# A change to a kernel

A Trainium2 kernel in raw Bass. Each change is traced through the code before it is run; then its result is given, and at the end why.

## The inputs

From the reference program:

~~~python
kernel_name = 'mk_adj_preln_d1_adj_512_c73bf2'
_drawn_inputs = setup_inputs
def setup_inputs(seed: int = 0):
    np.random.seed(seed)
    _w = jnp.asarray
    def _rec_inputs():
        import jax
        import jax.numpy as jnp
        _gk = jax.random.key(seed)
        x = -0.0002928 + 1 * jax.random.normal(jax.random.fold_in(_gk, 1), (16, 1024, 512), jnp.float32)
        _w = (1.0 + jnp.arange(1024, dtype=jnp.float32)) ** -0.5
        _w = _w / _w.mean()
        _pij = jnp.clip(0.0078125 * _w[:, None] * _w[None, :], 0.0, 1.0)
        _a = jax.random.uniform(jax.random.fold_in(_gk, 2), (1024, 1024)) < _pij
        _a = jnp.logical_or(_a, jnp.eye(1024, dtype=bool))
        _af = _a.astype(jnp.float32)
        adj = _af
        return x, adj
    x, adj = _rec_inputs()
    def _L0_gnn_setup():
        import jax, jax.numpy as jnp
        import numpy as np
        B, N, D = (4, 2048, 512)
        H, HD = (8, 64)
        key = jax.random.key(seed)
        ks = jax.random.split(key, 6)
        x = jax.random.normal(ks[0], (B, N, D), dtype=jnp.float32)
        adj = (jax.random.uniform(ks[1], (N, N)) < 0.1).astype(jnp.float32)
        adj = jnp.maximum(adj, jnp.eye(N, dtype=jnp.float32))
        s = 0.02
        Wq = jax.random.normal(ks[2], (D, H * HD), dtype=jnp.float32) * s
        Wk = jax.random.normal(ks[3], (D, H * HD), dtype=jnp.float32) * s
        Wv = jax.random.normal(ks[4], (D, H * HD), dtype=jnp.float32) * s
        bq = jnp.zeros((H * HD,), dtype=jnp.float32)
        bk = jnp.zeros((H * HD,), dtype=jnp.float32)
        bv = jnp.zeros((H * HD,), dtype=jnp.float32)
        return {'x': x, 'adj': adj, 'Wq': Wq, 'bq': bq, 'Wk': Wk, 'bk': bk, 'Wv': Wv, 'bv': bv}
    _L0_gnn_all = _L0_gnn_setup()
    _L0_gnn_in = {k: v for k, v in _L0_gnn_all.items() if k in ('Wq', 'bq', 'Wk', 'bk', 'Wv', 'bv', )}
    del _L0_gnn_all
    return {
        "x": x,
        "adj": adj,
        "L0_gnn_Wq": _L0_gnn_in["Wq"],
        "L0_gnn_bq": _L0_gnn_in["bq"],
        "L0_gnn_Wk": _L0_gnn_in["Wk"],
        "L0_gnn_bk": _L0_gnn_in["bk"],
        "L0_gnn_Wv": _L0_gnn_in["Wv"],
        "L0_gnn_bv": _L0_gnn_in["bv"],
    }
def setup_inputs(seed=0):
    import zlib
    import numpy as np
    out = dict(_drawn_inputs(seed))
    spreads = {'L0_gnn_bq': (0.0, 0.8), 'L0_gnn_bk': (0.0, 0.8), 'L0_gnn_bv': (0.0, 0.1)}
    factors = {'L0_gnn_Wq': 7.476, 'L0_gnn_Wk': 6.99}
    for name, (base, spread) in spreads.items():
        noise = np.random.default_rng([zlib.crc32(name.encode()), seed]).standard_normal(out[name].shape)
        drawn = base * np.exp(spread * noise) if base else spread * noise
        out[name] = jnp.asarray(drawn.astype(out[name].dtype))
    for name, factor in factors.items():
        out[name] = (out[name] * factor).astype(out[name].dtype)
    return out
~~~

## The kernel

This version passes the check below. Parts that the changes do not touch are left out, as marked.

~~~python
from contextlib import ExitStack
import numpy as np
import concourse.bass as bass
from concourse import mybir
F32 = mybir.dt.float32
F32R = mybir.dt.float32r
BF16 = mybir.dt.bfloat16
ALU = mybir.AluOpType
ACT = mybir.ActivationFunctionType
AX = mybir.AxisListType
P = 128
B, N, D, H = 16, 1024, 512, 8
HD = D // H
C = D // P
NB = N // P
PAIRS = H // 2
GROUPS = 2 * H
GB = NB // 2
UNITS = GROUPS * NB
SBLOCKS = H * NB
SCALE = float(HD) ** -0.5
EPS = 1e-5
MASKED = 1.0e9
HALF = N // 2
RING = 8
LEAD = 5
LAG = 2
QK_SLOTS = ((4, 6), (8, 9), (12, 14), (16, 17))
QK_START = {32 * p + s: (p, k) for p in range(PAIRS) for k, (s, _) in enumerate(QK_SLOTS)}
QK_AT = {32 * p + s: (p, k) for p in range(PAIRS) for k, (_, s) in enumerate(QK_SLOTS)}
HT_SLOTS = (83, 84, 86, 88, 92, 94, 96, 103)
HT_AT = {s: t for t, s in enumerate(HT_SLOTS)}
STATS_AT = {s - 4: t for t, s in enumerate(HT_SLOTS)}
V_FROM = UNITS - 6
V_AT = {V_FROM + j: (1, j) for j in range(6)} | {0: (0, 6), 1: (0, 7)}
V_SPLIT_AT = {s + 1: v for s, v in V_AT.items() if s + 1 < UNITS} | {0: (0, 5)}
XLN = 3
XLN_USES = [len(range(r, NB, XLN)) for r in range(XLN)]
def some(n):
    return not (isinstance(n, int) and n <= 0)
def adj_preln_kernel(nc, x, adj, Wq, bq, Wk, bk, Wv, bv, out):
    with ExitStack() as ctx:
        def sb(name, shape, dt=F32):
            return ctx.enter_context(nc.sbuf_tensor(name, shape, dt))
        def sem(name):
            return ctx.enter_context(nc.semaphore(name))
        wqk_dram = nc.dram_tensor("wqk_split", [PAIRS, P, 2 * C * 2 * P], F32, kind="Internal").ap()
        probs = sb("probs", [P, RING, N])
        mask = sb("mask", [P, NB, N], BF16)
        hT = sb("hT", [P, 2, C, N], F32R)
        vs = sb("vs", [P, NB, H, 2 * HD], F32R)
# ... lines 52 to 57 left out
        wv = sb("wv", [P, 2, C, D], F32R)
        wqk = sb("wqk", [P, 2, C, 2, P], F32R)
        pT = sb("pT", [P, 2, 2, GB * P], F32R)
        oT = sb("oT", [P, GB * P])
        xres = sb("xres", [P, 2, NB, P])
        xln = sb("xln", [P, XLN, D])
        proj = sb("proj", [P, HALF])
        vb = sb("vb", [P, D])
        bv_all = sb("bv_all", [P, D])
        bqk = sb("bqk", [P, 2, PAIRS])
        ident = sb("ident", [P, P])
        yparts = sb("yparts", [P, GB, 2, HD])
        y = sb("y", [P, GB, HD])
        negmax = sb("negmax", [P, RING])
        rowsum = sb("rowsum", [P, 2 * RING])
        rinv = sb("rinv", [P, 2, GB])
        bn = sb("bn", [P, XLN, nc.vector.BN_STATS_DIM])
        mv = sb("mv", [P, XLN, 2])
        rstd = sb("rstd", [P, XLN])
        negmean = sb("negmean", [P, XLN])
        minus_half = sb("minus_half", [P, 1])
        stage = probs[:, 0:6, :].rearrange("p a n -> p (a n)").rearrange(
            "p (w c n) -> p w c n", w=3, c=C)
        wqk_stage = vs[:, :, :, :].rearrange("p a h d -> p (a h d)").rearrange(
            "p (r w c l n) -> p r w c l n", r=PAIRS, w=2, c=C, l=2)
        S = ctx.enter_context(nc.psum_tensor("S", [P, 2, N], F32))
        T = ctx.enter_context(nc.psum_tensor("T", [P, 2, GB * P], F32))
        O = ctx.enter_context(nc.psum_tensor("O", [P, GB * P], F32))
        misc = ctx.enter_context(nc.psum_tensor("misc", [P, D], F32))
        w_in, adj_in, b_in = sem("w_in"), sem("adj_in"), sem("b_in")
        wv_split, wqk_split, wqk_stored = sem("wv_split"), sem("wqk_split"), sem("wqk_stored")
        w_hi, w_used = sem("w_hi"), sem("w_used")
        mask_made, mask_zero, consts, ident_zero = sem("mask_made"), sem("mask_zero"), sem("consts"), sem("ident_zero")
        bias_made = sem("bias_made")
        wqk_in = sem("wqk_in")
        xln_in = [sem(f"xln_in{r}") for r in range(XLN)]
        xres_in = [sem(f"xres_in{r}") for r in range(2)]
        stored = [sem(f"stored{r}") for r in range(2)]
        bn_done, mv_done, ln_part, ln_done = sem("bn_done"), sem("mv_done"), sem("ln_part"), sem("ln_done")
        h_turned, h_hi, h_lo = sem("h_turned"), sem("h_hi"), sem("h_lo")
        qk_mm, qk_evac, qk_ready = sem("qk_mm"), sem("qk_evac"), sem("qk_ready")
        qk_high, k_own, k_natural = sem("qk_high"), sem("k_own"), sem("k_natural")
        v_mm, v_biased, v_hi, v_ready = sem("v_mm"), sem("v_biased"), sem("v_hi"), sem("v_ready")
# ... lines 101 to 103 left out
        o_copied, o_turned, y_summed, y_scaled, y_added = (
            sem("o_copied"), sem("o_turned"), sem("y_summed"), sem("y_scaled"), sem("y_added"))
        dve_passed, gp_passed, sp_passed = sem("dve_passed"), sem("gp_passed"), sem("sp_passed")
        block = ctx.enter_context(nc.Block())
        def qk_buffers(pair, second):
            if not second:
                return qA[:, :], k1A[:, :], k2A[:, :]
            r = pair % 2
            return qB[:, r, :], k1B[:, r, :], k2B[:, r, :]
        def before(b, slot, is_y, last):
            uses = []
            for s in range(slot + 1):
                if s in V_AT and not (last and s >= V_FROM):
# ... lines 117 to 120 left out
                    uses.append((s, False, qk_evac, 4 * (PAIRS * b + p + 1) + k + 1))
                if s in HT_AT and not last:
                    uses.append((s, False, h_lo, NB * (b + 1) + HT_AT[s] + 1))
                if s % NB == LAG:
                    uses.append((s, True, y_copied, GROUPS * b + s // NB))
            at = [n for n, use in enumerate(uses) if use[:2] == (slot, is_y)][0]
            if at == 0:
                return v_biased, NB * b + 6
            return uses[at - 1][2:]
        @block.sync
        def _(sp):
            def load_xln(b, t):
                sp.sem_inc(sp_passed)
                sp.dma_start(xln[:, t % XLN, :], x[b, t * P:(t + 1) * P, :]).then_inc(xln_in[t % XLN], 16)
            def load_xres(b, p):
                sp.sem_inc(sp_passed)
                src = x[b].rearrange("(i t) c -> t i c", t=P)[:, :, p * P:(p + 1) * P]
                sp.dma_start(xres[:, p % 2], src).then_inc(xres_in[p % 2], 16)
            def load_wqk(p):
                sp.dma_start(wqk[:].rearrange("p w c l n -> p (w c l n)").bitcast(F32),
                             wqk_dram[p]).then_inc(wqk_in, 16)
            def store(b, p):
                sp.sem_inc(sp_passed)
                dst = out[b].rearrange("(i t) c -> t i c", t=P)[:, :, p * P:(p + 1) * P]
                sp.dma_start(dst, xres[:, p % 2]).then_inc(stored[p % 2], 16)
            for t in range(XLN):
                sp.dma_start(xln[:, t, :], x[0, t * P:(t + 1) * P, :]).then_inc(xln_in[t], 16)
            for w, src in enumerate((Wq, Wk, Wv)):
                sp.dma_start(stage[:, w], src.rearrange("(c p) n -> p c n", p=P)).then_inc(w_in, 16)
            for w, src in enumerate((bq, bk)):
                sp.dma_start(bqk[:, w, :], src.rearrange("(r p) -> p r", p=P),
                             allow_slow_non_contiguous=True).then_inc(b_in, 16)
            sp.dma_start(bv_all[:], bv.partition_broadcast(P)).then_inc(b_in, 16)
            sp.wait_ge(wqk_split, 4)
            sp.dma_start(wqk_dram.rearrange("r p n -> p r n"),
                         wqk_stage.rearrange("p r w c l n -> p r (w c l n)").bitcast(F32)).then_inc(wqk_stored, 16)
            sp.wait_ge(w_used, 1)
            sp.dma_start(probs[:, :, :], adj.rearrange("(i p) n -> p i n", p=P)).then_inc(adj_in, 16)
            sp.wait_ge(wqk_stored, 16)
            load_wqk(0)
            for t in range(XLN, NB):
                sp.wait_ge(h_turned, t - XLN + 1)
                load_xln(0, t)
            for p in range(2):
                load_xres(0, p)
            sp.wait_ge(qk_mm, 4)
            load_wqk(1)
            def body(b, first=False, last=False):
                for p in range(PAIRS):
                    if not (first and p == 0):
# ... lines 171 to 184 left out
                        load_wqk((p + 2) % PAIRS)
                    if last:
                        continue
                    if p == 1:
                        sp.wait_ge(h_turned, NB * (b + 1))
                        for t in range(XLN):
                            load_xln(b + 1, t)
                    if p == 2:
# ... lines 193 to 204 left out
        def _(gp):
            gp.memset(ident[:], 0.0).then_inc(ident_zero, 1)
            gp.memset(minus_half[:], -0.5).then_inc(ident_zero, 1)
            gp.wait_ge(ident_zero, 2)
            gp.affine_select(out=ident[:], in_=ident[:], compare_op=ALU.not_equal, fill=1.0, base=0,
                             pattern=[[-1, P]], channel_multiplier=1).then_inc(consts, 1)
            def normalise(b, t):
                r, n = t % XLN, NB * b + t
                gp.wait_ge(mv_done, n + 1)
                gp.sem_inc(gp_passed)
                gp.tensor_scalar(rstd[:, r:r + 1], mv[:, r, 1:2], EPS, None, ALU.add).then_inc(ln_part, 1)
                gp.tensor_scalar(negmean[:, r:r + 1], mv[:, r, 0:1], -1.0, None, ALU.mult).then_inc(ln_part, 1)
                gp.wait_ge(ln_part, 3 * n + 2)
                gp.tensor_tensor(rstd[:, r:r + 1], rstd[:, r:r + 1], minus_half[:], ALU.pow).then_inc(ln_part, 1)
                gp.wait_ge(ln_part, 3 * n + 3)
                gp.sem_inc(gp_passed)
                gp.tensor_scalar(xln[:, r, :], xln[:, r, :], negmean[:, r:r + 1], rstd[:, r:r + 1],
                                 ALU.add, ALU.mult).then_inc(ln_done, 1)
            def split_v(b, j):
                gp.wait_ge(v_hi, NB * b + j + 1)
                v3 = vs[:, j, :, :].bitcast(F32)
                gp.tensor_tensor(vs[:, j, :, HD:], vb[:].rearrange("p (h d) -> p h d", h=H),
                                 v3[:, :, :HD], ALU.subtract).then_inc(v_ready, 1)
            def k_low(b, p, k):
# ... lines 229 to 231 left out
                for second in range(2):
                    _, k1, k2 = qk_buffers(p, second)
                    rows = slice(HD * second, HD * second + HD)
                    gp.tensor_tensor(k2[rows, cols], proj[rows, :], k1[rows, cols].bitcast(F32),
                                     ALU.subtract).then_inc(k_natural, 1)
                    gp.wait_ge(k_natural, n + 1 + second)
                gp.sem_inc(gp_passed)
            def finish(b, g):
                n, p = GROUPS * b + g, (g // 4) % 2
                if some(n):
                    gp.wait_ge(y_added, n)
                gp.wait_ge(y_copied, n + 1)
                gp.tensor_tensor(y[:], yparts[:, :, 0], yparts[:, :, 1], ALU.add).then_inc(y_summed, 1)
                gp.wait_ge(inverted, n + 1)
                gp.wait_ge(y_summed, n + 1)
                gp.tensor_tensor(y[:], y[:], rinv[:, g % 2, :].unsqueeze(2).to_broadcast([P, GB, HD]),
                                 ALU.mult).then_inc(y_scaled, 1)
                gp.wait_ge(y_scaled, n + 1)
                if g % 4 == 0:
                    gp.wait_ge(xres_in[p], 16 * (2 * b + (g // 8) + 1))
                cols = HD * ((g // 2) % 2)
                dst = xres[:, p, GB * (g % 2):GB * (g % 2) + GB, cols:cols + HD]
                gp.tensor_tensor(dst, dst, y[:], ALU.add).then_inc(y_added, 1)
            for t in range(NB):
                normalise(0, t)
            for k in (0, 2):
                k_low(0, 0, k)
            for j in range(5):
                split_v(0, j)
            def body(b, first=False, last=False):
                for u in range(UNITS):
                    if u in STATS_AT and not last:
                        normalise(b + 1, STATS_AT[u])
                    if u in V_SPLIT_AT and not (last and u > V_FROM):
                        nxt, j = V_SPLIT_AT[u]
                        split_v(b + nxt, j)
                    if u - 1 in QK_AT and QK_AT[u - 1][1] % 2 == 0 and not (
                            last and QK_AT[u - 1][0] == PAIRS - 1):
                        k_low(b, QK_AT[u - 1][0] + 1, QK_AT[u - 1][1])
                    if u % NB == LAG and not (first and u == LAG):
                        if u == LAG:
                            finish(b - 1, GROUPS - 1)
                        else:
                            finish(b, u // NB - 1)
# ... lines 276 to 281 left out
        def _(pe):
            def turn_h(b, t, free=None):
                pe.wait_ge(ln_done, NB * b + t + 1)
                if free:
                    pe.wait_ge(*free)
                for c in range(C):
                    mm = pe.transpose(misc[:, c * P:(c + 1) * P], xln[:, t % XLN, c * P:(c + 1) * P], ident[:])
                mm.then_inc(h_turned, 1)
            def project_qk(b, p, k, part, free=None):
                w, half = 1 - k % 2, k // 2
                pair = PAIRS * b + p
                cols = slice(half * HALF, (half + 1) * HALF)
                if part == 0:
                    pe.wait_ge(h_lo, NB * (b + p // PAIRS) + GB * (half + 1))
                    pe.wait_ge(wqk_in, 16 * (pair + 1))
                    pe.wait_ge(*free)
                parts = [(c, wl, hl) for c in range(C) for wl, hl in ((0, 0), (0, 1), (1, 0))]
                count = len(parts) // 2
                for n in range(part * count, (part + 1) * count):
                    c, wl, hl = parts[n]
                    mm = pe.matmul(misc[:], wqk[:, w, c, wl, :], hT[:, hl, c, cols],
                                   start=n == 0, stop=n == len(parts) - 1)
                if part == 1:
                    mm.then_inc(qk_mm, 1)
            def project_v(b, j, free):
                pe.wait_ge(h_lo, NB * (b + 1))
                pe.wait_ge(*free)
                if isinstance(b, int) and b == 0:
                    pe.wait_ge(wv_split, 1)
                parts = [(c, wl, hl) for c in range(C) for wl, hl in ((0, 0), (1, 0), (0, 1))]
                for n, (c, wl, hl) in enumerate(parts):
                    mm = pe.matmul(misc[:], hT[:, hl, c, j * P:(j + 1) * P], wv[:, wl, c, :],
                                   start=n == 0, stop=n == len(parts) - 1)
                mm.then_inc(v_mm, 1)
# ... lines 316 to 376 left out
            for k in range(4):
                project_qk(0, 0, k, 0, (qk_evac, k) if k else (h_lo, NB))
                project_qk(0, 0, k, 1)
            for s in range(LEAD):
                score(0, s)
            for j in range(6):
                project_v(0, j, (v_biased, j) if j else (qk_evac, 4))
            def body(b, first=False, last=False):
                for u in range(UNITS):
                    if u % NB == LAG:
                        fill(b, u, last)
                        turn_probs(b, u)
                        score_ahead(b, u, last)
                        contract(b, u - LAG)
# ... lines 391 to 410 left out
        def _(act):
# ... lines 412 to 417 left out
            def copy_y(b, g):
                n = GROUPS * b + g
                act.wait_ge(o_turned, n + 1)
                if some(n):
                    act.wait_ge(y_summed, n)
                act.copy(yparts[:].rearrange("p i l d -> p (i l d)"), misc[:]).then_inc(y_copied, 1)
            def probs_hi(b, u):
                n = UNITS * b + u
# ... lines 426 to 438 left out
            def evacuate_qk(b, p, k):
                w, pair = 1 - k % 2, PAIRS * b + p
                act.wait_ge(qk_mm, 4 * pair + k + 1)
                if some(4 * pair + k):
                    act.wait_ge(qk_ready, 4 * pair + k)
                if k % 2:
                    act.wait_ge(k_natural, 4 * pair + k + 1)
                act.activation(proj[:], misc[:], ACT.Identity, bias=bqk[:, w, p % PAIRS:p % PAIRS + 1],
                               scale=-SCALE if w == 0 else 1.0).then_inc(qk_evac, 1)
            def high(b, p, k, second):
                cols = slice(k // 2 * HALF, (k // 2 + 1) * HALF)
                q, k1, _ = qk_buffers(p, second)
                at = HD if second else 0
                if not second:
                    act.wait_ge(qk_evac, 4 * (PAIRS * b + p) + k + 1)
                if k % 2:
                    act.copy(q[at:at + HD, cols], proj[at:at + HD, :]).then_inc(qk_high, 1)
                else:
                    act.copy(k1[HD - at:2 * HD - at, cols], proj[at:at + HD, :]).then_inc(qk_high, 1)
            def h_high(b, t):
                act.wait_ge(h_turned, NB * b + t + 1)
                act.activation(hT[:, 0, :, t * P:(t + 1) * P], misc[:].rearrange("p (c n) -> p c n", c=C),
                               ACT.Relu).then_inc(h_hi, 1)
            def v_high(b, j):
                act.wait_ge(v_biased, NB * b + j + 1)
                used = UNITS * (b - 1) + UNITS - NB + j + 1
                if some(used):
                    act.wait_ge(contracted, used)
                act.copy(vs[:, j, :, :HD], vb[:].rearrange("p (h d) -> p h d", h=H)).then_inc(v_hi, 1)
# ... lines 468 to 471 left out
                evacuate_qk(0, 0, k)
                high(0, 0, k, 0)
                high(0, 0, k, 1)
            for s in range(LEAD - 1):
                exponential(0, s)
            act.wait_ge(wqk_stored, 16)
            for j in range(5):
                v_high(0, j)
            def body(b, first=False, last=False):
                for u in range(UNITS):
                    if u == 1 and not first:
# ... lines 483 to 513 left out
        def _(dve):
            def stats(b, t):
                r, n = t % XLN, NB * b + t
                dve.wait_ge(xln_in[r], 16 * (XLN_USES[r] * b + t // XLN + 1))
                if some(n - XLN + 1):
                    dve.wait_ge(ln_done, n - XLN + 1)
                dve.bn_stats(bn[:, r, :], xln[:, r, :]).then_inc(bn_done, 1)
                dve.wait_ge(bn_done, n + 1)
                dve.sem_inc(dve_passed)
                dve.bn_aggr(mv[:, r, :], bn[:, r, :]).then_inc(mv_done, 1)
            def h_low(b, t):
                dve.wait_ge(h_hi, NB * b + t + 1)
                cols = slice(t * P, (t + 1) * P)
                dve.scalar_tensor_tensor(hT[:, 1, :, cols], misc[:].rearrange("p (c n) -> p c n", c=C), 0.0,
                                         hT[:, 0, :, cols].bitcast(F32), ALU.max, ALU.subtract).then_inc(h_lo, 1)
            def k_high(b, p, k):
# ... lines 530 to 532 left out
                for second in range(2):
                    _, k1, _ = qk_buffers(p, second)
                    rows = slice(HD * second, HD * second + HD)
                    dve.tensor_copy(k1[rows, cols], proj[rows, :]).then_inc(k_own, 1)
            def low_across(b, p, k, second):
                n = 4 * (PAIRS * b + p) + k
                cols = slice(k // 2 * HALF, (k // 2 + 1) * HALF)
                q, k1, k2 = qk_buffers(p, second)
                hi, lo = (q, q) if k % 2 else (k1, k2)
                at = HD if second else 0
                if k % 2:
                    dve.wait_ge(qk_high, 2 * n + 1 + second)
                else:
                    dve.wait_ge(k_own, n + 1 + second)
                    if second:
                        dve.wait_ge(qk_high, 2 * n + 2)
                        dve.wait_ge(k_natural, n + 2)
                done = dve.tensor_tensor(lo[HD - at:2 * HD - at, cols], proj[at:at + HD, :],
                                         hi[at:at + HD, cols].bitcast(F32), ALU.subtract)
                if second:
                    done.then_inc(qk_ready, 1)
            def bias_v(b, j):
                n = NB * b + j
                dve.wait_ge(v_mm, n + 1)
                if some(n):
                    dve.wait_ge(v_ready, n)
                dve.tensor_tensor(vb[:], misc[:], bv_all[:], ALU.add).then_inc(v_biased, 1)
            def shift(b, s):
                n = SBLOCKS * b + s
                dve.wait_ge(scored, n + 1)
                dve.sem_inc(dve_passed)
                dve.tensor_tensor_reduce(S[:, s % 2, :], S[:, s % 2, :], mask[:, s % NB, :], 1.0,
                                         3.0e38, ALU.add, ALU.min,
                                         negmax[:, s % RING:s % RING + 1]).then_inc(shifted, 1)
# ... lines 567 to 570 left out
            def invert(b, g):
                n, r = GROUPS * b + g, g % 2
                if some(n - 1):
                    dve.wait_ge(y_added, n - 1)
                dve.wait_ge(exped, GB * (n + 1))
                at = GB * g % (2 * RING)
                dve.reciprocal(rinv[:, r, :], rowsum[:, at:at + GB]).then_inc(inverted, 1)
            dve.wait_ge(b_in, 48)
            dve.tensor_scalar(bqk[:, 0, :], bqk[:, 0, :], -SCALE, None, ALU.mult).then_inc(bias_made, 1)
            dve.wait_ge(w_in, 48)
            for w in range(2):
                src = stage[:, w].rearrange("p c (r n) -> p c r n", r=PAIRS)
                for r in range(PAIRS):
                    hi = dve.tensor_copy(wqk_stage[:, r, w, :, 0, :], src[:, :, r, :])
                hi.then_inc(w_hi, 1)
            dve.tensor_copy(wv[:, 0], stage[:, 2]).then_inc(w_hi, 1)
            dve.wait_ge(w_hi, 3)
            for w in range(2):
                src = stage[:, w].rearrange("p c (r n) -> p c r n", r=PAIRS)
                for r in range(PAIRS):
                    lo = dve.tensor_tensor(wqk_stage[:, r, w, :, 1, :], src[:, :, r, :],
                                           wqk_stage[:, r, w, :, 0, :].bitcast(F32), ALU.subtract)
                lo.then_inc(wqk_split, 2)
            dve.tensor_tensor(wv[:, 1], stage[:, 2], wv[:, 0].bitcast(F32), ALU.subtract).then_inc(wv_split, 1)
            dve.wait_ge(wv_split, 1)
            dve.sem_inc(w_used, 1)
            for t in range(NB):
                stats(0, t)
                if t >= 1:
                    h_low(0, t - 1)
            h_low(0, NB - 1)
            dve.wait_ge(adj_in, 16)
            for i in range(NB):
                last = dve.tensor_scalar(mask[:, i, :], probs[:, i, :], 0.0, MASKED, ALU.is_equal, ALU.mult)
            last.then_inc(mask_made, 1)
            dve.wait_ge(mask_made, 1)
            for k in range(4):
                if k % 2 == 0:
                    k_high(0, 0, k)
                low_across(0, 0, k, 0)
                low_across(0, 0, k, 1)
            for s in range(LEAD):
                shift(0, s)
            for j in range(6):
                bias_v(0, j)
            def body(b, first=False, last=False):
                for u in range(UNITS):
                    if u == LAG and not first:
                        invert(b - 1, GROUPS - 1)
                    if u > LAG and u % NB == LAG:
                        invert(b, u // NB - 1)
                    v_now = u in V_AT and not (last and u >= V_FROM)
                    if v_now and u % NB == LAG:
                        bias_v(b + V_AT[u][0], V_AT[u][1])
                    probs_low(b, u)
                    s = u // 2 + LEAD
                    if u % 2 == 0 and s < SBLOCKS:
                        shift(b, s)
                    if u % 2 == 0 and s >= SBLOCKS and not last:
                        shift(b + 1, s - SBLOCKS)
                    if v_now and u % NB != LAG:
                        bias_v(b + V_AT[u][0], V_AT[u][1])
                    for ago in range(1, 4):
                        if u - ago in QK_AT and not (last and QK_AT[u - ago][0] == PAIRS - 1):
                            p, k = QK_AT[u - ago]
                            if ago == 1 and k % 2 == 0:
                                k_high(b, p + 1, k)
                            second = ago - 1 if k % 2 else ago - 2
                            if second in (0, 1):
                                low_across(b, p + 1, k, second)
                    if u - 1 in HT_AT and not last:
                        h_low(b + 1, HT_AT[u - 1])
                    if u in STATS_AT and not last:
                        stats(b + 1, STATS_AT[u])
            body(0, first=True)
# ... lines 646 to 649 left out
_INS = ["x", "adj", "L0_gnn_Wq", "L0_gnn_bq", "L0_gnn_Wk", "L0_gnn_bk", "L0_gnn_Wv", "L0_gnn_bv"]
def kernel(**inputs):
# ... lines 652 to 655 left out
    for name in _INS:
        a = np.ascontiguousarray(inputs[name])
        arrays[f"in_{name}"] = a
        args.append(nc.dram_tensor(f"in_{name}", a.shape, mybir.dt.from_np(a.dtype), kind="ExternalInput").ap())
    args.append(nc.dram_tensor("out_0", (B, N, D), F32, kind="ExternalOutput").ap())
# ... lines 661 to 664 left out
~~~

## The check

Each version is built for the chip and then run in the instruction-level simulator with its race detector on. The run must end, and the outputs must be finite and agree with the reference within bounds. A version can fail by a data race, a semaphore race, a deadlock, NaN or inf, wrong values, a read of memory that it has not written, or a refusal by the build. The simulator fills memory that was never written with NaN and refuses most reads of bytes that still belong to an earlier tile.

## Change 1, to the kernel above

~~~diff
--- before.py
+++ after.py
@@ -28,12 +28,14 @@
 QK_SLOTS = ((4, 6), (8, 9), (12, 14), (16, 17))
 QK_START = {32 * p + s: (p, k) for p in range(PAIRS) for k, (s, _) in enumerate(QK_SLOTS)}
 QK_AT = {32 * p + s: (p, k) for p in range(PAIRS) for k, (_, s) in enumerate(QK_SLOTS)}
-HT_SLOTS = (83, 84, 86, 88, 92, 94, 96, 103)
+HT_SLOTS = (83, 85, 87, 89, 91, 93, 95, 97)
 HT_AT = {s: t for t, s in enumerate(HT_SLOTS)}
-STATS_AT = {s - 4: t for t, s in enumerate(HT_SLOTS)}
-V_FROM = UNITS - 6
-V_AT = {V_FROM + j: (1, j) for j in range(6)} | {0: (0, 6), 1: (0, 7)}
-V_SPLIT_AT = {s + 1: v for s, v in V_AT.items() if s + 1 < UNITS} | {0: (0, 5)}
+NORM_AT = {s - 3: t for t, s in enumerate(HT_SLOTS)}
+STATS_AT = {10 * t + 3: t for t in range(NB)}
+V_FROM = UNITS - 5
+V_EARLY = UNITS - V_FROM
+V_AT = {V_FROM + j: (1, j) for j in range(V_EARLY)} | {0: (0, 5), 1: (0, 6), 3: (0, 7)}
+V_SPLIT_AT = {s + 1: v for s, v in V_AT.items() if s + 1 < UNITS} | {0: (0, V_EARLY - 1)}
 XLN = 3
 XLN_USES = [len(range(r, NB, XLN)) for r in range(XLN)]
 def some(n):
@@ -61,32 +63,35 @@
         oT = sb("oT", [P, GB * P])
         xres = sb("xres", [P, 2, NB, P])
         xln = sb("xln", [P, XLN, D])
-        proj = sb("proj", [P, HALF])
+        proj = sb("proj", [P, 2, HALF])
         vb = sb("vb", [P, D])
         bv_all = sb("bv_all", [P, D])
         bqk = sb("bqk", [P, 2, PAIRS])
         ident = sb("ident", [P, P])
         yparts = sb("yparts", [P, GB, 2, HD])
-        y = sb("y", [P, GB, HD])
         negmax = sb("negmax", [P, RING])
         rowsum = sb("rowsum", [P, 2 * RING])
         rinv = sb("rinv", [P, 2, GB])
         bn = sb("bn", [P, XLN, nc.vector.BN_STATS_DIM])
-        mv = sb("mv", [P, XLN, 2])
-        rstd = sb("rstd", [P, XLN])
-        negmean = sb("negmean", [P, XLN])
+        mv = sb("mv", [P, NB, 2])
+        rstd = sb("rstd", [P, NB])
+        negmean = sb("negmean", [P, NB])
         minus_half = sb("minus_half", [P, 1])
         stage = probs[:, 0:6, :].rearrange("p a n -> p (a n)").rearrange(
             "p (w c n) -> p w c n", w=3, c=C)
-        wqk_stage = vs[:, :, :, :].rearrange("p a h d -> p (a h d)").rearrange(
-            "p (r w c l n) -> p r w c l n", r=PAIRS, w=2, c=C, l=2)
+        wqk_stage = vs[:, 0:6, :, :].rearrange("p a h d -> p (a h d)").rearrange(
+            "p (r w c l n) -> p r w c l n", r=PAIRS - 1, w=2, c=C, l=2)
+        x0 = [probs[:, 6:8, :].rearrange("p a (t n) -> p (a t) n", n=D),
+              xres[:, :, :, :].rearrange("p a i c -> p (a i c)").rearrange("p (t n) -> p t n", n=D)]
         S = ctx.enter_context(nc.psum_tensor("S", [P, 2, N], F32))
         T = ctx.enter_context(nc.psum_tensor("T", [P, 2, GB * P], F32))
         O = ctx.enter_context(nc.psum_tensor("O", [P, GB * P], F32))
         misc = ctx.enter_context(nc.psum_tensor("misc", [P, D], F32))
-        w_in, adj_in, b_in = sem("w_in"), sem("adj_in"), sem("b_in")
+        w_in, adj_in = [sem(f"w_in{w}") for w in range(3)], [sem(f"adj_in{i}") for i in range(4)]
+        x0_in, b_in = [sem(f"x0_in{i}") for i in range(2)], sem("b_in")
         wv_split, wqk_split, wqk_stored = sem("wv_split"), sem("wqk_split"), sem("wqk_stored")
-        w_hi, w_used = sem("w_hi"), sem("w_used")
+        w0_split = sem("w0_split")
+        w_hi = sem("w_hi")
         mask_made, mask_zero, consts, ident_zero = sem("mask_made"), sem("mask_zero"), sem("consts"), sem("ident_zero")
         bias_made = sem("bias_made")
         wqk_in = sem("wqk_in")
@@ -110,6 +115,8 @@
                 return qA[:, :], k1A[:, :], k2A[:, :]
             r = pair % 2
             return qB[:, r, :], k1B[:, r, :], k2B[:, r, :]
+        def x_tile(b, t):
+            return xln[:, t % XLN, :] if some(b) else x0[t // GB][:, t % GB, :]
         def before(b, slot, is_y, last):
             uses = []
             for s in range(slot + 1):
@@ -125,7 +132,7 @@
                     uses.append((s, True, y_copied, GROUPS * b + s // NB))
             at = [n for n, use in enumerate(uses) if use[:2] == (slot, is_y)][0]
             if at == 0:
-                return v_biased, NB * b + 6
+                return v_biased, NB * b + V_EARLY
             return uses[at - 1][2:]
         @block.sync
         def _(sp):
@@ -143,27 +150,35 @@
                 sp.sem_inc(sp_passed)
                 dst = out[b].rearrange("(i t) c -> t i c", t=P)[:, :, p * P:(p + 1) * P]
                 sp.dma_start(dst, xres[:, p % 2]).then_inc(stored[p % 2], 16)
-            for t in range(XLN):
-                sp.dma_start(xln[:, t, :], x[0, t * P:(t + 1) * P, :]).then_inc(xln_in[t], 16)
-            for w, src in enumerate((Wq, Wk, Wv)):
-                sp.dma_start(stage[:, w], src.rearrange("(c p) n -> p c n", p=P)).then_inc(w_in, 16)
+            for i in range(2):
+                src = x[0, i * HALF:(i + 1) * HALF].rearrange("(t p) n -> p t n", p=P)
+                sp.dma_start(x0[i], src).then_inc(x0_in[i], 16)
+            for w, src in ((1, Wk), (0, Wq), (2, Wv)):
+                sp.dma_start(stage[:, w], src.rearrange("(c p) n -> p c n", p=P)).then_inc(w_in[w], 16)
             for w, src in enumerate((bq, bk)):
                 sp.dma_start(bqk[:, w, :], src.rearrange("(r p) -> p r", p=P),
                              allow_slow_non_contiguous=True).then_inc(b_in, 16)
             sp.dma_start(bv_all[:], bv.partition_broadcast(P)).then_inc(b_in, 16)
-            sp.wait_ge(wqk_split, 4)
-            sp.dma_start(wqk_dram.rearrange("r p n -> p r n"),
-                         wqk_stage.rearrange("p r w c l n -> p r (w c l n)").bitcast(F32)).then_inc(wqk_stored, 16)
-            sp.wait_ge(w_used, 1)
-            sp.dma_start(probs[:, :, :], adj.rearrange("(i p) n -> p i n", p=P)).then_inc(adj_in, 16)
-            sp.wait_ge(wqk_stored, 16)
-            load_wqk(0)
-            for t in range(XLN, NB):
-                sp.wait_ge(h_turned, t - XLN + 1)
-                load_xln(0, t)
+            adj_blocks = adj.rearrange("(i p) n -> p i n", p=P)
+            def load_adj(i):
+                sp.dma_start(probs[:, 2 * i:2 * i + 2, :], adj_blocks[:, 2 * i:2 * i + 2]).then_inc(adj_in[i], 16)
+            sp.wait_ge(h_turned, GB)
+            load_adj(3)
+            sp.wait_ge(wqk_split, 2)
+            load_adj(0)
+            load_adj(1)
+            sp.dma_start(wqk_dram[0], wqk[:].rearrange("p w c l n -> p (w c l n)").bitcast(F32)
+                         ).then_inc(wqk_stored, 16)
+            sp.dma_start(wqk_dram[1:].rearrange("r p n -> p r n"),
+                         wqk_stage.rearrange("p r w c l n -> p r (w c l n)").bitcast(F32)
+                         ).then_inc(wqk_stored, 16)
+            sp.wait_ge(wv_split, 1)
+            load_adj(2)
+            sp.wait_ge(h_turned, NB)
             for p in range(2):
                 load_xres(0, p)
             sp.wait_ge(qk_mm, 4)
+            sp.wait_ge(wqk_stored, 32)
             load_wqk(1)
             def body(b, first=False, last=False):
                 for p in range(PAIRS):
@@ -185,8 +200,15 @@
                         load_wqk((p + 2) % PAIRS)
                     if last:
                         continue
+                    if p < 2:
+                        for t in range(p * GB, (p + 1) * GB):
+                            if t < XLN:
+                                sp.wait_ge(h_turned, NB * (b + 1))
+                            else:
+                                sp.wait_ge(bn_done, NB * (b + 1) + t - XLN + 1)
+                            load_xln(b + 1, t)
                     if p == 1:
-                        sp.wait_ge(h_turned, NB * (b + 1))
+                        sp.wait_ge(bn_done, NB * (b + 2))
                         for t in range(XLN):
                             load_xln(b + 1, t)
                     if p == 2:
@@ -208,17 +230,22 @@
             gp.wait_ge(ident_zero, 2)
             gp.affine_select(out=ident[:], in_=ident[:], compare_op=ALU.not_equal, fill=1.0, base=0,
                              pattern=[[-1, P]], channel_multiplier=1).then_inc(consts, 1)
-            def normalise(b, t):
-                r, n = t % XLN, NB * b + t
+            def spread(b, t):
+                n = NB * b + t
                 gp.wait_ge(mv_done, n + 1)
                 gp.sem_inc(gp_passed)
-                gp.tensor_scalar(rstd[:, r:r + 1], mv[:, r, 1:2], EPS, None, ALU.add).then_inc(ln_part, 1)
-                gp.tensor_scalar(negmean[:, r:r + 1], mv[:, r, 0:1], -1.0, None, ALU.mult).then_inc(ln_part, 1)
+                gp.tensor_scalar(rstd[:, t:t + 1], mv[:, t, 1:2], EPS, None, ALU.add).then_inc(ln_part, 1)
+                gp.tensor_scalar(negmean[:, t:t + 1], mv[:, t, 0:1], -1.0, None, ALU.mult).then_inc(ln_part, 1)
                 gp.wait_ge(ln_part, 3 * n + 2)
-                gp.tensor_tensor(rstd[:, r:r + 1], rstd[:, r:r + 1], minus_half[:], ALU.pow).then_inc(ln_part, 1)
-                gp.wait_ge(ln_part, 3 * n + 3)
+                gp.tensor_tensor(rstd[:, t:t + 1], rstd[:, t:t + 1], minus_half[:], ALU.pow).then_inc(ln_part, 1)
+            def normalise(b, t):
+                r = t % XLN
+                if some(b):
+                    gp.wait_ge(xln_in[r], 16 * (XLN_USES[r] * (2 * b - 1) + t // XLN + 1))
+                gp.wait_ge(ln_part, 3 * (NB * b + t + 1))
                 gp.sem_inc(gp_passed)
-                gp.tensor_scalar(xln[:, r, :], xln[:, r, :], negmean[:, r:r + 1], rstd[:, r:r + 1],
+                tile = x_tile(b, t)
+                gp.tensor_scalar(tile, tile, negmean[:, t:t + 1], rstd[:, t:t + 1],
                                  ALU.add, ALU.mult).then_inc(ln_done, 1)
             def split_v(b, j):
                 gp.wait_ge(v_hi, NB * b + j + 1)
@@ -232,36 +259,39 @@
                 for second in range(2):
                     _, k1, k2 = qk_buffers(p, second)
                     rows = slice(HD * second, HD * second + HD)
-                    gp.tensor_tensor(k2[rows, cols], proj[rows, :], k1[rows, cols].bitcast(F32),
+                    gp.tensor_tensor(k2[rows, cols], proj[rows, k % 2, :], k1[rows, cols].bitcast(F32),
                                      ALU.subtract).then_inc(k_natural, 1)
                     gp.wait_ge(k_natural, n + 1 + second)
                 gp.sem_inc(gp_passed)
             def finish(b, g):
                 n, p = GROUPS * b + g, (g // 4) % 2
-                if some(n):
-                    gp.wait_ge(y_added, n)
+                y = yparts[:, :, 0]
                 gp.wait_ge(y_copied, n + 1)
-                gp.tensor_tensor(y[:], yparts[:, :, 0], yparts[:, :, 1], ALU.add).then_inc(y_summed, 1)
+                gp.tensor_tensor(y, y, yparts[:, :, 1], ALU.add).then_inc(y_summed, 1)
                 gp.wait_ge(inverted, n + 1)
                 gp.wait_ge(y_summed, n + 1)
-                gp.tensor_tensor(y[:], y[:], rinv[:, g % 2, :].unsqueeze(2).to_broadcast([P, GB, HD]),
+                gp.tensor_tensor(y, y, rinv[:, g % 2, :].unsqueeze(2).to_broadcast([P, GB, HD]),
                                  ALU.mult).then_inc(y_scaled, 1)
                 gp.wait_ge(y_scaled, n + 1)
                 if g % 4 == 0:
                     gp.wait_ge(xres_in[p], 16 * (2 * b + (g // 8) + 1))
                 cols = HD * ((g // 2) % 2)
                 dst = xres[:, p, GB * (g % 2):GB * (g % 2) + GB, cols:cols + HD]
-                gp.tensor_tensor(dst, dst, y[:], ALU.add).then_inc(y_added, 1)
+                gp.tensor_tensor(dst, dst, y, ALU.add).then_inc(y_added, 1)
+            for t in range(NB):
+                spread(0, t)
             for t in range(NB):
                 normalise(0, t)
             for k in (0, 2):
                 k_low(0, 0, k)
-            for j in range(5):
+            for j in range(V_EARLY - 1):
                 split_v(0, j)
             def body(b, first=False, last=False):
                 for u in range(UNITS):
                     if u in STATS_AT and not last:
-                        normalise(b + 1, STATS_AT[u])
+                        spread(b + 1, STATS_AT[u])
+                    if u in NORM_AT and not last:
+                        normalise(b + 1, NORM_AT[u])
                     if u in V_SPLIT_AT and not (last and u > V_FROM):
                         nxt, j = V_SPLIT_AT[u]
                         split_v(b + nxt, j)
@@ -285,7 +315,7 @@
                 if free:
                     pe.wait_ge(*free)
                 for c in range(C):
-                    mm = pe.transpose(misc[:, c * P:(c + 1) * P], xln[:, t % XLN, c * P:(c + 1) * P], ident[:])
+                    mm = pe.transpose(misc[:, c * P:(c + 1) * P], x_tile(b, t)[:, c * P:(c + 1) * P], ident[:])
                 mm.then_inc(h_turned, 1)
             def project_qk(b, p, k, part, free=None):
                 w, half = 1 - k % 2, k // 2
@@ -293,7 +323,10 @@
                 cols = slice(half * HALF, (half + 1) * HALF)
                 if part == 0:
                     pe.wait_ge(h_lo, NB * (b + p // PAIRS) + GB * (half + 1))
-                    pe.wait_ge(wqk_in, 16 * (pair + 1))
+                    if some(pair):
+                        pe.wait_ge(wqk_in, 16 * pair)
+                    else:
+                        pe.wait_ge(w0_split, 2)
                     pe.wait_ge(*free)
                 parts = [(c, wl, hl) for c in range(C) for wl, hl in ((0, 0), (0, 1), (1, 0))]
                 count = len(parts) // 2
@@ -377,14 +410,13 @@
             for k in range(4):
                 project_qk(0, 0, k, 0, (qk_evac, k) if k else (h_lo, NB))
                 project_qk(0, 0, k, 1)
+            for j in range(V_EARLY):
+                project_v(0, j, (v_biased, j) if j else (qk_evac, 4))
             for s in range(LEAD):
                 score(0, s)
-            for j in range(6):
-                project_v(0, j, (v_biased, j) if j else (qk_evac, 4))
             def body(b, first=False, last=False):
                 for u in range(UNITS):
                     if u % NB == LAG:
-                        fill(b, u, last)
                         turn_probs(b, u)
                         score_ahead(b, u, last)
                         contract(b, u - LAG)
@@ -419,7 +451,7 @@
                 n = GROUPS * b + g
                 act.wait_ge(o_turned, n + 1)
                 if some(n):
-                    act.wait_ge(y_summed, n)
+                    act.wait_ge(y_added, n)
                 act.copy(yparts[:].rearrange("p i l d -> p (i l d)"), misc[:]).then_inc(y_copied, 1)
             def probs_hi(b, u):
                 n = UNITS * b + u
@@ -439,11 +471,9 @@
             def evacuate_qk(b, p, k):
                 w, pair = 1 - k % 2, PAIRS * b + p
                 act.wait_ge(qk_mm, 4 * pair + k + 1)
-                if some(4 * pair + k):
-                    act.wait_ge(qk_ready, 4 * pair + k)
-                if k % 2:
-                    act.wait_ge(k_natural, 4 * pair + k + 1)
-                act.activation(proj[:], misc[:], ACT.Identity, bias=bqk[:, w, p % PAIRS:p % PAIRS + 1],
+                if some(4 * pair + k - 1):
+                    act.wait_ge(qk_ready, 4 * pair + k - 1)
+                act.activation(proj[:, k % 2], misc[:], ACT.Identity, bias=bqk[:, w, p % PAIRS:p % PAIRS + 1],
                                scale=-SCALE if w == 0 else 1.0).then_inc(qk_evac, 1)
             def high(b, p, k, second):
                 cols = slice(k // 2 * HALF, (k // 2 + 1) * HALF)
@@ -452,9 +482,9 @@
                 if not second:
                     act.wait_ge(qk_evac, 4 * (PAIRS * b + p) + k + 1)
                 if k % 2:
-                    act.copy(q[at:at + HD, cols], proj[at:at + HD, :]).then_inc(qk_high, 1)
+                    act.copy(q[at:at + HD, cols], proj[at:at + HD, k % 2, :]).then_inc(qk_high, 1)
                 else:
-                    act.copy(k1[HD - at:2 * HD - at, cols], proj[at:at + HD, :]).then_inc(qk_high, 1)
+                    act.copy(k1[HD - at:2 * HD - at, cols], proj[at:at + HD, k % 2, :]).then_inc(qk_high, 1)
             def h_high(b, t):
                 act.wait_ge(h_turned, NB * b + t + 1)
                 act.activation(hT[:, 0, :, t * P:(t + 1) * P], misc[:].rearrange("p (c n) -> p c n", c=C),
@@ -472,11 +502,11 @@
                 evacuate_qk(0, 0, k)
                 high(0, 0, k, 0)
                 high(0, 0, k, 1)
+            act.wait_ge(wqk_stored, 32)
+            for j in range(V_EARLY - 1):
+                v_high(0, j)
             for s in range(LEAD - 1):
                 exponential(0, s)
-            act.wait_ge(wqk_stored, 16)
-            for j in range(5):
-                v_high(0, j)
             def body(b, first=False, last=False):
                 for u in range(UNITS):
                     if u == 1 and not first:
@@ -514,13 +544,14 @@
         def _(dve):
             def stats(b, t):
                 r, n = t % XLN, NB * b + t
-                dve.wait_ge(xln_in[r], 16 * (XLN_USES[r] * b + t // XLN + 1))
-                if some(n - XLN + 1):
-                    dve.wait_ge(ln_done, n - XLN + 1)
-                dve.bn_stats(bn[:, r, :], xln[:, r, :]).then_inc(bn_done, 1)
+                if some(b):
+                    dve.wait_ge(xln_in[r], 16 * (XLN_USES[r] * 2 * (b - 1) + t // XLN + 1))
+                else:
+                    dve.wait_ge(x0_in[t // GB], 16)
+                dve.bn_stats(bn[:, r, :], x_tile(b, t)).then_inc(bn_done, 1)
                 dve.wait_ge(bn_done, n + 1)
                 dve.sem_inc(dve_passed)
-                dve.bn_aggr(mv[:, r, :], bn[:, r, :]).then_inc(mv_done, 1)
+                dve.bn_aggr(mv[:, t, :], bn[:, r, :]).then_inc(mv_done, 1)
             def h_low(b, t):
                 dve.wait_ge(h_hi, NB * b + t + 1)
                 cols = slice(t * P, (t + 1) * P)
@@ -533,7 +564,7 @@
                 for second in range(2):
                     _, k1, _ = qk_buffers(p, second)
                     rows = slice(HD * second, HD * second + HD)
-                    dve.tensor_copy(k1[rows, cols], proj[rows, :]).then_inc(k_own, 1)
+                    dve.tensor_copy(k1[rows, cols], proj[rows, k % 2, :]).then_inc(k_own, 1)
             def low_across(b, p, k, second):
                 n = 4 * (PAIRS * b + p) + k
                 cols = slice(k // 2 * HALF, (k // 2 + 1) * HALF)
@@ -547,7 +578,7 @@
                     if second:
                         dve.wait_ge(qk_high, 2 * n + 2)
                         dve.wait_ge(k_natural, n + 2)
-                done = dve.tensor_tensor(lo[HD - at:2 * HD - at, cols], proj[at:at + HD, :],
+                done = dve.tensor_tensor(lo[HD - at:2 * HD - at, cols], proj[at:at + HD, k % 2, :],
                                          hi[at:at + HD, cols].bitcast(F32), ALU.subtract)
                 if second:
                     done.then_inc(qk_ready, 1)
@@ -577,58 +608,59 @@
                 dve.reciprocal(rinv[:, r, :], rowsum[:, at:at + GB]).then_inc(inverted, 1)
             dve.wait_ge(b_in, 48)
             dve.tensor_scalar(bqk[:, 0, :], bqk[:, 0, :], -SCALE, None, ALU.mult).then_inc(bias_made, 1)
-            dve.wait_ge(w_in, 48)
-            for w in range(2):
-                src = stage[:, w].rearrange("p c (r n) -> p c r n", r=PAIRS)
-                for r in range(PAIRS):
-                    hi = dve.tensor_copy(wqk_stage[:, r, w, :, 0, :], src[:, :, r, :])
-                hi.then_inc(w_hi, 1)
-            dve.tensor_copy(wv[:, 0], stage[:, 2]).then_inc(w_hi, 1)
-            dve.wait_ge(w_hi, 3)
-            for w in range(2):
-                src = stage[:, w].rearrange("p c (r n) -> p c r n", r=PAIRS)
-                for r in range(PAIRS):
-                    lo = dve.tensor_tensor(wqk_stage[:, r, w, :, 1, :], src[:, :, r, :],
-                                           wqk_stage[:, r, w, :, 0, :].bitcast(F32), ALU.subtract)
-                lo.then_inc(wqk_split, 2)
-            dve.tensor_tensor(wv[:, 1], stage[:, 2], wv[:, 0].bitcast(F32), ALU.subtract).then_inc(wv_split, 1)
-            dve.wait_ge(wv_split, 1)
-            dve.sem_inc(w_used, 1)
             for t in range(NB):
                 stats(0, t)
-                if t >= 1:
-                    h_low(0, t - 1)
-            h_low(0, NB - 1)
-            dve.wait_ge(adj_in, 16)
-            for i in range(NB):
-                last = dve.tensor_scalar(mask[:, i, :], probs[:, i, :], 0.0, MASKED, ALU.is_equal, ALU.mult)
-            last.then_inc(mask_made, 1)
-            dve.wait_ge(mask_made, 1)
+            def split_w(w, r):
+                src = stage[:, w, :, r * P:(r + 1) * P]
+                parts = wqk[:, w] if r == 0 else wqk_stage[:, r - 1, w]
+                dve.tensor_copy(parts[:, :, 0, :], src).then_inc(w_hi, 1)
+                return src, parts
+            for rs in ((0,), range(1, PAIRS)):
+                for w in (1, 0):
+                    if 0 in rs:
+                        dve.wait_ge(w_in[w], 16)
+                    for r in rs:
+                        src, parts = split_w(w, r)
+                        dve.wait_ge(w_hi, 1 + (1 - w) + r * 2 if r == 0 else 2 + (1 - w) * (PAIRS - 1) + r)
+                        lo = dve.tensor_tensor(parts[:, :, 1, :], src, parts[:, :, 0, :].bitcast(F32),
+                                               ALU.subtract)
+                    lo.then_inc(w0_split if 0 in rs else wqk_split, 1)
+                if 0 in rs:
+                    for t in range(NB):
+                        h_low(0, t)
+            dve.wait_ge(w_in[2], 16)
+            dve.tensor_copy(wv[:, 0], stage[:, 2]).then_inc(w_hi, 1)
+            dve.wait_ge(w_hi, 2 * PAIRS + 1)
+            dve.tensor_tensor(wv[:, 1], stage[:, 2], wv[:, 0].bitcast(F32), ALU.subtract).then_inc(wv_split, 1)
             for k in range(4):
                 if k % 2 == 0:
                     k_high(0, 0, k)
                 low_across(0, 0, k, 0)
                 low_across(0, 0, k, 1)
+            for j in range(V_EARLY):
+                bias_v(0, j)
+            for i in (3, 0, 1, 2):
+                dve.wait_ge(adj_in[i], 16)
+                dve.tensor_scalar(mask[:, 2 * i:2 * i + 2, :], probs[:, 2 * i:2 * i + 2, :], 0.0, MASKED,
+                                  ALU.is_equal, ALU.mult).then_inc(mask_made, 1)
+            dve.wait_ge(mask_made, 4)
             for s in range(LEAD):
                 shift(0, s)
-            for j in range(6):
-                bias_v(0, j)
             def body(b, first=False, last=False):
                 for u in range(UNITS):
                     if u == LAG and not first:
                         invert(b - 1, GROUPS - 1)
                     if u > LAG and u % NB == LAG:
                         invert(b, u // NB - 1)
-                    v_now = u in V_AT and not (last and u >= V_FROM)
-                    if v_now and u % NB == LAG:
-                        bias_v(b + V_AT[u][0], V_AT[u][1])
                     probs_low(b, u)
+                    if u - 1 in HT_AT and not last:
+                        h_low(b + 1, HT_AT[u - 1])
                     s = u // 2 + LEAD
                     if u % 2 == 0 and s < SBLOCKS:
                         shift(b, s)
                     if u % 2 == 0 and s >= SBLOCKS and not last:
                         shift(b + 1, s - SBLOCKS)
-                    if v_now and u % NB != LAG:
+                    if u in V_AT and not (last and u >= V_FROM):
                         bias_v(b + V_AT[u][0], V_AT[u][1])
                     for ago in range(1, 4):
                         if u - ago in QK_AT and not (last and QK_AT[u - ago][0] == PAIRS - 1):
@@ -638,8 +670,6 @@
                             second = ago - 1 if k % 2 else ago - 2
                             if second in (0, 1):
                                 low_across(b, p + 1, k, second)
-                    if u - 1 in HT_AT and not last:
-                        h_low(b + 1, HT_AT[u - 1])
                     if u in STATS_AT and not last:
                         stats(b + 1, STATS_AT[u])
             body(0, first=True)
~~~

### Trace

1. The diff in order:
   - Slot tables: `HT_SLOTS`, new `NORM_AT`, `STATS_AT = {10 * t + 3: ...}`, `V_FROM = UNITS - 5`, `V_AT`, `V_SPLIT_AT`.
   - Buffers: `proj` gets two halves, `y` goes, `mv`/`rstd`/`negmean` hold NB columns, `wqk_stage` shrinks to `vs[:, 0:6]`, `x0` lies on `probs[:, 6:8]` and `xres`.
   - Semaphores: `w_in`, `adj_in` become lists, `x0_in` and `w0_split` are new, `w_used` goes.
   - Sync: batch 0 loads go to `x0`, adjacency comes in four parts, pair 0 stays in `wqk`, x is loaded twice per later batch.
   - GpSimd: `normalise` is split into `spread` and `normalise`; `finish` works in `yparts`.
   - PE: `x_tile`, the pair 0 wait, V before the scores, no `fill` at LAG.
   - ACT: `copy_y` waits on `y_added`, `proj[:, k % 2]`, reordered prologue.
   - DVE: `stats` waits, weight split, mask parts, `h_low` moved up.

2. Tables. UNITS = 16 * 8 = 128, so V_FROM = 123 and V_AT has 123..127, 0, 1, 3. Does removing `fill` at `u % NB == LAG` lose a slot? Residues mod 8: V 3..7, 0, 1, 3; HT 3, 5, 7, 1 repeated; QK starts 4 and 0; QK ends 6 and 1. None is 2, so no work is lost. `V_SPLIT_AT` gives 124..127, 0:(0,4), 1, 2, 4: every block once.

3. Views. `wqk_stage`: 6*8*128 = 6144 and 3*2*4*2*128 = 6144. `x0[0]`: 2*1024 = 4*512. `x0[1]`: 2*8*128 = 2048 = 4*512. All agree. `load_adj(3)` overwrites `probs[:, 6:8]` after `h_turned` 4, when tiles 0..3 are turned; `load_xres` waits for 8. Stage parts 0 and 1 (rows 0..3 of `probs`) are released by `wqk_split` 2, part 2 by `wv_split`. Each overwrite has its wait.

4. `w_hi` counts: r = 0 gives 1 (w = 1) and 2 (w = 0). Then w = 1, r = 1..3 gives 3, 4, 5, and w = 0 gives 6, 7, 8. `wv` waits for 9 = 2*4+1. Each equals the increments so far. `load_wqk(1)` waits `qk_mm` 4 and `wqk_stored` 32, and pair 1 waits `wqk_in` 16, which that first load supplies. Consistent.

5. `proj` halves: `evacuate_qk` k waits `qk_ready` 4*pair+k-1, so the value two back has been consumed. For even k, the last `low_across` waits `k_natural` n+2, so GpSimd's read is covered too. `copy_y` waits `y_added` n, the last reader of `yparts`. Closed. As `mv[:, t]` is reused, `spread(b, t)` must precede the next batch's aggregate: `h_low(b, t)` waits through `h_hi`, `h_turned`, `ln_done`, which follows it.

6. x counts in later batches: `XLN_USES` = [3, 3, 2], doubled per batch. For batch 1, `stats` waits 16*(0 + t//3 + 1) and `normalise` waits 16*(uses + t//3 + 1). Matching. The second pass starts after `bn_done` NB*(b+2).

7. When does the first pass arrive? In body(0), DVE at u = 3 reaches `stats(b + 1, STATS_AT[u])` with t = 0 and waits `xln_in[0]` >= 16. The prologue no longer loads `xln`, so the increment must come from sync's body, p = 0. There the new block `if p < 2:` stands after `load_wqk((p + 2) % PAIRS)` and `if last: continue`. Does something hold sync before that point?

8. At p = 0 that call loads pair 2 into `wqk`, declared `[P, 2, C, 2, P]`, with no pair index: one buffer. Pair 1's weights sit in it and are read by `project_qk(0, 1, k, ...)` in slots 4 to 17 of body(0). The wait before the call is in the left-out lines; for the buffer to be safe it has to cover pair 1's fourth projection, `qk_mm` 8. It cannot be skipped at first p = 0, since p = 1 loads pair 3 and nothing else supplies pair 2.

9. Can `qk_mm` reach 8 while DVE stands at u = 3? Projection k = 3 shares `misc` and needs `qk_evac` for k = 2. `evacuate_qk(0, 1, 2)` waits `qk_ready` >= 4*1+2-1 = 5. The fifth increment comes from `low_across(b, p + 1, 0, 1)`. For even k, `second = ago - 2`, so it runs at ago = 3, u = 6+3 = 9 on DVE. The ScalarE and VectorE queues are strict FIFO, as the Trainium skill's PSUM page states, so DVE does not pass its wait at u = 3 to reach u = 9.

10. The cycle: DVE at u = 3 waits for the `xln` load; sync waits for `qk_mm` 8 before issuing it; PE waits for `qk_evac` of k = 2; ACT waits for `qk_ready` 5; DVE owes that at u = 9. A second instance: t = 4 at u = 43 needs the p = 1 loads, behind pair 2's projections, which end at slot 49. In the old schedule the first `stats` stood at 79 and its loads at p = 1 came after slot 49, so no such cycle existed.

11. `misc` in the first batch: `project_v(0, 7)` is now at slot 3. If `fill` uses `before`, the preceding use is the LAG entry with `y_copied`, GROUPS*0+0 = 0, which is met at once, though no copy happened at u = 2. Is `bias_v(0, 6)`, run by DVE at u = 1 after `probs_low(0, 1)`, ordered before that matmul? A wait of slot 3 on `probs_low(1)` would stop just short of it. `fill`, `turn_probs` and `contract` are left out, so this stays an open possibility of a race.

12. Weighing. The weight, `x0`, `proj` and `mv` rewrites close by their printed waits. The wait cycle follows from printed order plus the guard a single `wqk` buffer requires, and holds on every schedule. The `misc` overwrite at slot 3 could be reported earlier but depends on unseen lines. The forecast is a hang in the first batch, DVE standing at its first `xln_in` wait.

Verdict before the run: it deadlocks (chance of passing: 17 in 100).

### Result

The version failed with a data race.

~~~text
PsumBankConflict: PSUM bank conflict (core 0): DVE READ(misc) and the earlier PE WRITE(misc) both use PSUM bank 7, partitions 0-31, and nothing orders them: the earlier instruction is PE instruction #217 and engine DVE is only synchronized with PE instructions through #196.
Prior Instruction I-1644 :  PE Matmult out=[dt.float32@misc_set:[[512, 128], [1, 512]]] in=[dt.float32r@wv_set+2560:[[4096, 128], [1, 512]], dt.float32r@hT_set+1920:[[8192, 128], [1, 128]]] start_tensor_calc=False stop_tensor_calc=False tile_size=(128, 128) tile_position=(0, 0) 
Current Instruction I-10918 : DVE TensorTensor wait:S[v_ready]>=6 out=[dt.float32@vb_set:[[512, 128], [1, 512]]] in=[dt.float32@misc_set:[[512, 128], [1, 512]], dt.float32@bv_all_set:[[512, 128], [1, 512]]] op=AluOpType.add  update:S[v_biased]++1
~~~

## Trying a fix

Step 11 found it: `hT_set+1920` is c = 1, j = 7, so PE #217 is `project_v(0, 7)`, and `v_ready` 6 names `bias_v(0, 6)`. In batch 0 `before` must pass on the previous user's wait. Step 10's cycle, likely hidden behind, is cut too.

~~~diff
--- before.py
+++ after.py
@@ -130,5 +130,6 @@
                     uses.append((s, False, h_lo, NB * (b + 1) + HT_AT[s] + 1))
                 if s % NB == LAG:
-                    uses.append((s, True, y_copied, GROUPS * b + s // NB))
+                    n = GROUPS * b + s // NB
+                    uses.append((s, True) + ((y_copied, n) if some(n) else uses[-1][2:]))
             at = [n for n, use in enumerate(uses) if use[:2] == (slot, is_y)][0]
             if at == 0:
@@ -183,4 +184,11 @@
             def body(b, first=False, last=False):
                 for p in range(PAIRS):
+                    if p < 2 and not last:
+                        for t in range(p * GB, (p + 1) * GB):
+                            if t < XLN:
+                                sp.wait_ge(h_turned, NB * (b + 1))
+                            else:
+                                sp.wait_ge(bn_done, NB * (b + 1) + t - XLN + 1)
+                            load_xln(b + 1, t)
                     if not (first and p == 0):
                         sp.wait_ge(y_added, 4 * (PAIRS * b + p))
@@ -201,11 +209,4 @@
                     if last:
                         continue
-                    if p < 2:
-                        for t in range(p * GB, (p + 1) * GB):
-                            if t < XLN:
-                                sp.wait_ge(h_turned, NB * (b + 1))
-                            else:
-                                sp.wait_ge(bn_done, NB * (b + 1) + t - XLN + 1)
-                            load_xln(b + 1, t)
                     if p == 1:
                         sp.wait_ge(bn_done, NB * (b + 2))
~~~

Slot 3 of batch 0 now likely waits for `v_biased` 7, which DVE gives at u = 1. The first x pass is issued before the weight guard: t = 0 is there for u = 3, and t = 7 waits only for the statistics at u = 43, before pair 2's projections end. Stores and residual loads now follow those waits; by the printed slots they are still in time. Left-out waits, or another fault behind these, remain the risk. Chance of passing: 70 in 100.

The patched version passed the check.

The pass confirms that the race at slot 3 is gone; the patched version was not run on a chip. Using the slot 1 entry's wait there cures it. That this entry names `v_biased` 7, and that `fill` waits on what `before` returns, is inferred, since those lines are left out. Moving the first x pass rests on a guessed guard before `load_wqk`, and no run tested that hunk alone, so the hang is not proven.

## Why change 1 failed

A wait for a count of zero orders nothing; that comes from the code and the message. Before the change blocks 6 and 7 stood at slots 0 and 1, ahead of the zero entry. The Trainium skill's PSUM page says a TensorE write meeting a VectorE read in one bank and quadrant raises `PSUM_COLLISION` and mostly spoils the read, so on a chip block 6 could come out wrong.

The trace in hindsight. Step 12 went wrong, in ranking. Step 11 had the fault, but left it as "an open possibility of a race" because `fill` is not printed. It already held most of what decides the case: the `before` entry is zero for b = 0, and block 6 is read at u = 1. The hang stands at u = 3, so the race lies ahead of it in DVE's order, which step 12 noticed only as "could be reported earlier".

Steps 7 to 10 follow from the printed waits plus an assumed guard on the single `wqk`. The first run stopped at the race, so it neither shows nor refutes the hang. The patched version issues the first x pass ahead of that guard, so its pass does not settle the question either. "Holds on every schedule" was too strong with the guard unseen.

To carry over. When a user of a shared PSUM bank is moved past an entry in a table that hands each user the previous user's release, evaluate the returned wait for the first batch: a threshold of zero orders nothing, so the user before that entry must be waited for instead, unless another wait already orders it.
